# A change to a kernel

A Trainium2 kernel in raw Bass. Each change is traced through the code before it is run; then its result is given, and at the end why.

## The inputs

From the reference program:

~~~python
kernel_name = 'mk_xattn_ffn_d1_seqx_r2_228e2e'
~~~

The reference program's inputs, by name, type and shape:

~~~text
x: float32 [8, 1024, 1024]
ctx_2048: float32 [8, 64, 1024]
mask_BxS2_bk0: bool [8, 64]
L0_ffn_weight: float32 [1024, 1024]
L0_ffn_lora_A: float32 [8, 16, 1024]
L0_ffn_lora_B: float32 [8, 1024, 16]
L0_ffn_router_w: float32 [8, 1024]
~~~

## The kernel

This version passes the check below. Parts that the changes do not touch are left out, as marked.

~~~python
import concourse.bass as bass
from concourse import mybir
from contextlib import ExitStack
def xattn_lora_moe_kernel(
    nc: bass.Bass,
    x_in: bass.AP,
    xT_in: bass.AP,
    ctx_in: bass.AP,
    ctxT_in: bass.AP,
    mask_in: bass.AP,
    wT_in: bass.AP,
    bT_in: bass.AP,
    xn_dram: bass.AP,
    out: bass.AP,
):
    f32 = mybir.dt.float32
    f32r = mybir.dt.float32r
    u8 = mybir.dt.uint8
    u32 = mybir.dt.uint32
    ALU = mybir.AluOpType
    ACT = mybir.ActivationFunctionType
    AX = mybir.AxisListType
    P = 128
    NT, _, D = x_in.shape
    NB, M, _ = ctx_in.shape
    ER, O = bT_in.shape
    WC = wT_in.shape[2]
    LR = WC - O
    E = LR - ER
    R = ER // E
    C = D // P
    HC = C // 2
    H = 512
    TPB = NT // NB
    T2 = 2 * P
    XS = 4
    Q = 4
    QP = P // Q
    DQ = D // Q
    TS = 2
    QS = Q // TS
    EPS = 1e-5
    SCALING = 2.0
    SCALE = float(D) ** -0.5
    MASKED = 1e30
    assert D == 2 * H and O == 2 * H and M * 2 == P and ER == P and TPB % XS == 0
    SIDE = WC // 6 * 2
    W0 = O - 2 * SIDE
    GROUPS = [(0, W0 + LR), (W0 + LR, SIDE), (W0 + LR + SIDE, SIDE)]
    OUTS = [(0, W0), (W0, SIDE), (W0 + SIDE, SIDE)]
    G = len(GROUPS)
    WPARTS = 4
    CP = C // WPARTS
    def count(tile, per, more=0):
        b, j = tile
        return b * (TPB * per) + (j * per + more)
    def after(tile, n):
        return (tile[0], tile[1] + n)
    def exists(tile):
        return not isinstance(tile[0], int) or tile[0] * TPB + tile[1] < NT
    def slot(tile):
        return tile[1] % XS
    def pairs(tile, per, more=0):
        b, j = tile
        return b * (TPB // 2 * per) + (j // 2 * per + more)
    stack = ExitStack()
    with stack:
        def sb(name, shape, dt=f32):
            return stack.enter_context(nc.sbuf_tensor(name, shape, dt))
        def ps(name, shape):
            return stack.enter_context(nc.psum_tensor(name, shape, f32))
        def sem(name):
            return stack.enter_context(nc.semaphore(name))
# ... lines 74 to 79 left out
        ctx_hi = sb("ctx_hi", [P, D], f32r)
        ctx_lo = sb("ctx_lo", [P, D], f32r)
        ctx_raw = sb("ctx_raw", [P, D])
# ... lines 83 to 93 left out
        xT_raw = sb("xT_raw", [P, 2, C, T2])
        xT_hi = sb("xT_hi", [P, C, T2], f32r)
        xT_lo = sb("xT_lo", [P, C, T2], f32r)
        sT = sb("sT", [P, T2])
        x2T = sb("x2T", [P, C, P])
# ... lines 99 to 101 left out
        one_dth = sb("one_dth", [P, P])
        iota8 = sb("iota8", [P, E])
        neg_half = sb("neg_half", [P, 1])
        stats1 = sb("stats1", [P, 12])
        mean_var1 = sb("mean_var1", [P, 2])
        var_eps1 = sb("var_eps1", [P, 1])
        rstd1 = sb("rstd1", [P, 1])
        stats2 = sb("stats2", [P, 12])
        mean_var2 = sb("mean_var2", [P, 2])
        var_eps2 = sb("var_eps2", [P, 1])
        rstd2 = sb("rstd2", [P, 1])
# ... lines 113 to 123 left out
        top8 = sb("top8", [P, 8])
        top8_at = sb("top8_at", [P, 8], u32)
        top2_at = sb("top2_at", [P, 2])
        gate_num = sb("gate_num", [P, 2])
        gate_den = sb("gate_den", [P, 1])
        gate_inv = sb("gate_inv", [P, 1])
        gate = sb("gate", [P, 2])
        gate_a = sb("gate_a", [P, E])
        gate_b = sb("gate_b", [P, E])
        w_dense = sb("w_dense", [P, E])
        h = sb("h", [P, ER])
# ... lines 135 to 142 left out
        def base_bank(tile, g):
            return base_ps[g][tile[1] % len(base_ps[g])]
        def lr_ps(tile):
            return base_bank(tile, 0)[:, W0:W0 + LR]
        def half(t, i):
            return t[:, i * H:(i + 1) * H]
        def chunks(t, i):
            return t[:, i * HC:(i + 1) * HC, :].rearrange("p c n -> p (c n)")
        def c_half(t, i):
            return t[:, i * HC:(i + 1) * HC, :]
        def w_columns(t, g):
            c0, n = GROUPS[g]
            return t[:, :, c0:c0 + n]
        def w_part(t, g, r):
            return w_columns(t, g)[:, r * CP:(r + 1) * CP, :]
        def raw_part(g, r):
            return w_raw[g % 2][:, r * CP:(r + 1) * CP, 0:GROUPS[g][1]]
        x_loaded = [sem(f"x_loaded{s}") for s in range(XS)]
# ... lines 161 to 163 left out
        ctx_loaded = [sem(f"ctx_loaded{i}") for i in range(3)]
        w_loaded = [sem(f"w_loaded{g}") for g in range(G)]
        b_loaded = sem("b_loaded")
        CONSTANTS = E + 4
        constants_ready = sem("constants_ready")
        ident_zeroed = sem("ident_zeroed")
        waits_alone = sem("waits_alone")
        w_hi_done = [sem(f"w_hi_done{g}") for g in range(G)]
        w_split = [sem(f"w_split{g}") for g in range(G)]
# ... lines 173 to 179 left out
        ctx_hi_done = sem("ctx_hi_done")
        ctx_split = sem("ctx_split")
        mask_step = sem("mask_step")
        ln1_step = sem("ln1_step")
        rstd1_done = sem("rstd1_done")
        xT_hi_done = sem("xT_hi_done")
        xT_split = sem("xT_split")
        sT_done = sem("sT_done")
# ... lines 188 to 196 left out
        ln2_step = sem("ln2_step")
        rstd2_done = sem("rstd2_done")
# ... lines 199 to 205 left out
        x2T_split = sem("x2T_split")
        lr_done = sem("lr_done")
        router_step = sem("router_step")
        gate_exp_done = sem("gate_exp_done")
        h_done = sem("h_done")
# ... lines 211 to 214 left out
        FREE = 2 * G
        out_done = sem("out_done")
        block = stack.enter_context(nc.Block())
        def w_low(engine, g, r):
            engine.wait_ge(w_hi_done[g], r + 1)
            engine.tensor_tensor(w_part(w_lo, g, r), raw_part(g, r), w_part(w_hi, g, r).bitcast(f32),
                                 ALU.subtract).then_inc(w_split[g], 1)
        @block.sync
        def _(sp):
            def load_x(tile):
                b, j = tile
                sp.dma_start(x[:, slot(tile), :], x_in[b * TPB + j]).then_inc(x_loaded[slot(tile)], 16)
            def load_xT(tile):
                b, j = tile
                k = j // 2 % 2
                for i in range(2):
                    sp.dma_start(c_half(xT_raw[:, k], i), c_half(xT_in[b * (TPB // 2) + j // 2], i))\
                      .then_inc(xT_loaded[k][i], 16)
            def load_ctx(b):
                sp.dma_start(ctx_raw[0:M, :], ctx_in[b]).then_inc(ctx_loaded[0], 16)
                sp.dma_start(ctx_raw[M:P, :], ctx_in[b]).then_inc(ctx_loaded[1], 16)
                sp.dma_start(mask_raw[:, :], mask_in[b].partition_broadcast(P)).then_inc(ctx_loaded[2], 16)
            def load_w(g):
                c0, n = GROUPS[g]
                sp.dma_start(w_raw[g % 2][:, :, 0:n], wT_in[:, :, c0:c0 + n]).then_inc(w_loaded[g], 16)
            def load_ctxT(b):
                sp.dma_start(ctxT_raw[:, :, :], ctxT_in[b]).then_inc(ctxT_loaded, 16)
            def xn_out(tile):
                sp.wait_ge(xn_done, count(tile, 1, 1))
                sp.dma_start(xn_dram, xn[:, :]).then_inc(xn_stored, 16)
            def xq_in(tile):
                sp.wait_ge(xn_stored, count(tile, 16, 16))
                for a in range(Q):
                    sp.dma_start(xq[a * QP:(a + 1) * QP, :, :],
                                 xn_dram[:, a * DQ:(a + 1) * DQ].rearrange("(g n) e -> n g e", n=QP))\
                      .then_inc(xq_loaded, 16)
# ... lines 251 to 257 left out
            load_w(1)
            sp.dma_start(b_raw, bT_in).then_inc(b_loaded, 16)
            load_x((0, 2))
            xn_out((0, 0))
            xq_in((0, 0))
            sp.wait_ge(w_split[0], WPARTS)
            load_w(2)
            sp.wait_ge(xT_split, 2)
            load_xT((0, 4))
            sp.wait_ge(b_split, 1)
            load_x((0, 3))
            xn_out((0, 1))
            xq_in((0, 1))
            def step(tile):
                b, j = tile
                if exists(after(tile, 2)):
                    xn_out(after(tile, 2))
                sp.wait_ge(out_done, count(tile, G, FREE + G))
                sp.dma_start(out[b * TPB + j], x[:, slot(tile), :]).then_inc(stored[slot(tile)], 16)
                if exists(after(tile, 2)):
                    xq_in(after(tile, 2))
                if j % 2 == 1 and exists(after(tile, 5)):
                    sp.wait_ge(xT_split, pairs(after(tile, 1), 2, 2))
                    load_xT(after(tile, 5))
                if exists(after(tile, XS)):
                    sp.wait_ge(stored[slot(tile)], b * (16 * TPB // XS) + 16 * (j // XS + 1))
                    load_x(after(tile, XS))
                if j == 0 and exists((b, TPB)):
                    sp.wait_ge(ctx_split, b + 1)
                    sp.wait_ge(mask_step, b * 3 + 3)
                    load_ctx(b + 1)
                    sp.wait_ge(ctx_centred, b + 1)
                    load_ctxT(b + 1)
            with sp.Fori(0, NB - 1) as b:
# ... lines 292 to 295 left out
            for s in range(XS):
                sp.wait_ge(stored[s], 16 * NT // XS)
        @block.gpsimd
        def _(pool):
            pool.memset(ident[:, :], 0.0).then_inc(ident_zeroed, 1)
            pool.wait_ge(ident_zeroed, 1)
            pool.affine_select(out=ident[:, :], in_=ident[:, :], compare_op=ALU.not_equal, fill=1.0,
                               base=0, pattern=[[-1, P]], channel_multiplier=1).then_inc(constants_ready, 1)
            for e in range(E):
                pool.memset(iota8[:, e:e + 1], float(e)).then_inc(constants_ready, 1)
            pool.memset(gate_num[:, 0:1], 1.0).then_inc(constants_ready, 1)
            pool.memset(neg_half[:, :], -0.5).then_inc(constants_ready, 1)
            pool.wait_ge(constants_ready, CONSTANTS - 1)
            def rstd(tile, var_eps, out_, steps, done):
                pool.wait_ge(steps, count(tile, 4, 4))
                pool.tensor_tensor(out_[:, :], var_eps[:, :], neg_half[:, :], ALU.pow).then_inc(done, 1)
            def ctx_low(b):
                pool.wait_ge(ctx_hi_done, b + 1)
                pool.tensor_tensor(ctx_lo[:, :], ctx_raw[:, :], ctx_hi[:, :].bitcast(f32),
                                   ALU.subtract).then_inc(ctx_split, 1)
            def norm1(tile):
                rstd(tile, var_eps1, rstd1, ln1_step, rstd1_done)
            def norm2(tile):
                rstd(tile, var_eps2, rstd2, ln2_step, rstd2_done)
                pool.wait_ge(neg_mean2_done, count(tile, 1, 1))
                pool.wait_ge(rstd2_done, count(tile, 1, 1))
                pool.tensor_tensor(shift2[:, :], neg_mean2[:, :], rstd2[:, :], ALU.mult).then_inc(shift2_done, 1)
            def xT_low(tile, i):
                pool.wait_ge(xT_hi_done, pairs(tile, 2, i + 1))
                pool.tensor_tensor(c_half(xT_lo, i), c_half(xT_raw[:, tile[1] // 2 % 2], i),
                                   c_half(xT_hi, i).bitcast(f32), ALU.subtract).then_inc(xT_split, 1)
            def step(tile):
                b, j = tile
                if j == TPB - 2 and exists((b, TPB)):
                    ctx_low(b + 1)
                if j % 2 == 1 and exists(after(tile, 3)):
                    xT_low(after(tile, 3), 0)
                if exists(after(tile, 2)):
                    norm1(after(tile, 2))
                if j % 2 == 1 and exists(after(tile, 3)):
                    xT_low(after(tile, 3), 1)
                if exists(after(tile, 2)):
                    norm2(after(tile, 2))
            norm1((0, 0))
            ctx_low(0)
            for r in range(2, WPARTS):
                w_low(pool, 0, r)
            norm2((0, 0))
            norm1((0, 1))
            for i in range(2):
                xT_low((0, 2), i)
            pool.wait_ge(b_loaded, 16)
            pool.tensor_copy(b_hi[:, :], b_raw).then_inc(b_hi_done, 1)
            pool.wait_ge(b_hi_done, 1)
            pool.tensor_tensor(b_lo[:, :], b_raw, b_hi[:, :].bitcast(f32), ALU.subtract).then_inc(b_split, 1)
            norm2((0, 1))
            for r in range(WPARTS):
                w_low(pool, G - 1, r)
            with pool.Fori(0, NB - 1) as b:
                for j in range(TPB):
                    step((b, j))
            for j in range(TPB):
                step((NB - 1, j))
        @block.scalar
        def _(act):
            def ctxT_high(b):
                act.wait_ge(ctx_centred, b + 1)
                act.copy(ctxT[:, :, 0:M], ctxT_centred[:, :, :]).then_inc(ctxT_hi_done, 1)
            def ctx_high(b):
                act.wait_ge(ctx_loaded[0], b * 16 + 16)
                act.wait_ge(ctx_loaded[1], b * 16 + 16)
                act.wait_ge(readout_done, count((b, 0), 2))
                act.copy(ctx_hi[:, :], ctx_raw[:, :]).then_inc(ctx_hi_done, 1)
            def xT_high(tile, i):
                b, j = tile
                k = j // 2 % 2
                act.wait_ge(xT_loaded[k][i], b * (16 * TPB // 4) + 16 * (j // 4 + 1))
                act.wait_ge(sT_done, pairs(tile, 1))
                act.copy(c_half(xT_hi, i), c_half(xT_raw[:, k], i)).then_inc(xT_hi_done, 1)
            def sT_copy(tile):
                act.wait_ge(sT_done, pairs(tile, 1, 1))
                act.wait_ge(scores_done, count(tile, 1))
                act.copy(sT[:, :], s_ps[:, 0:T2]).then_inc(sT_copied, 1)
            def softmax_exp(tile):
                act.wait_ge(softmax_step, count(tile, 5, 3))
                act.wait_ge(e_split_done, count(tile, 1))
                act.wait_ge(x1_done, count(tile, 2))
                act.wait_ge(eT_done, count(tile, 1))
                act.activation(e_all[:, :], s_all[:, :], ACT.Exp, bias=neg_max[:, :],
                               accum_out=e_sum[:, :]).then_inc(exp_done, 1)
                act.activation(e_split[:, 0:M], s_all[:, :], ACT.Exp, bias=neg_max[:, :]).then_inc(exp_done, 1)
            def eT_copy(tile):
                act.wait_ge(eT_done, count(tile, 1, 1))
                act.wait_ge(readout_done, count(tile, 2))
                act.copy(eT[:, :], et_ps).then_inc(eT_copied, 1)
            def norm2(tile):
                act.wait_ge(shift2_done, count(tile, 1, 1))
                act.wait_ge(x2T_done, count(tile, TS))
                act.activation(xn[:, :], x[:, slot(tile), :], ACT.Identity, bias=shift2[:, :],
                               scale=rstd2[:, :]).then_inc(xn_done, 1)
            def x2T_high(tile):
                act.wait_ge(x2T_done, count(tile, TS, TS))
                for i in range(2):
                    act.copy(chunks(xT2_hi[:, tile[1] % 2], i), chunks(x2T, i)).then_inc(x2T_hi_done, 1)
            def gate_exp(tile):
                act.wait_ge(router_step, count(tile, 9, 1))
                act.activation(gate_num[:, 1:2], top8[:, 0:1], ACT.Exp, bias=top8[:, 1:2],
                               scale=-1.0).then_inc(gate_exp_done, 1)
            def hT_high(tile):
                act.wait_ge(hT_done, count(tile, 1, 1))
                act.copy(hT_hi[:, :], h_ps[:, 0:P]).then_inc(hT_hi_done, 1)
            def w_high(g, r):
                act.wait_ge(w_loaded[g], 16)
                act.copy(w_part(w_hi, g, r), raw_part(g, r)).then_inc(w_hi_done[g], 1)
            def step(tile):
                b, j = tile
                nxt, nxt2 = after(tile, 1), after(tile, 2)
                if exists(nxt):
                    norm2(nxt)
                if j % 2 == 1 and exists(after(tile, 3)):
                    for i in range(2):
                        xT_high(after(tile, 3), i)
                if j == TPB - 2 and exists((b, TPB)):
                    ctx_high(b + 1)
                gate_exp(tile)
                if j % 2 == 0 and exists(nxt2):
                    sT_copy(nxt2)
                if exists(nxt2):
                    softmax_exp(nxt2)
                if j == TPB - 3 and exists((b, TPB)):
                    ctxT_high(b + 1)
                hT_high(tile)
                if exists(nxt2):
                    eT_copy(nxt2)
                if exists(nxt):
                    x2T_high(nxt)
            act.wait_ge(constants_ready, CONSTANTS - 1)
            act.activation(one_dth[:, :], ident[:, :], ACT.Copy, bias=1.0 / D, scale=0.0).then_inc(constants_ready, 1)
            act.wait_ge(constants_ready, CONSTANTS)
            ctxT_high(0)
            for i in range(2):
                xT_high((0, 0), i)
            ctx_high(0)
            sT_copy((0, 0))
            softmax_exp((0, 0))
            w_high(0, 0)
            eT_copy((0, 0))
            for r in range(1, WPARTS):
                w_high(0, r)
            for i in range(2):
                xT_high((0, 2), i)
            norm2((0, 0))
            softmax_exp((0, 1))
            eT_copy((0, 1))
            x2T_high((0, 0))
            for g in range(1, G):
                for r in range(WPARTS):
                    w_high(g, r)
# ... lines 454 to 457 left out
                step((NB - 1, j))
        @block.vector
        def _(dve):
            def mask(b):
                dve.wait_ge(ctx_loaded[2], b * 16 + 16)
                dve.tensor_copy(mask_f[:, :], mask_raw[:, :]).then_inc(mask_step, 1)
                dve.wait_ge(mask_step, b * 3 + 1)
                dve.tensor_scalar(mask_bias[:, :], mask_f[:, :], -1.0, MASKED, ALU.add, ALU.mult)\
                   .then_inc(mask_step, 1)
                dve.reduce_max(any_valid[:, :], mask_f[:, :], AX.X).then_inc(mask_step, 1)
            def ctx_sum_chunks(b):
                dve.wait_ge(ctxT_loaded, b * 16 + 16)
                dve.tensor_reduce(out=ctx_sum[:, :], in_=ctxT_raw[:, :, :].rearrange("p c m -> p m c"), axis=AX.X,
                                  op=ALU.add).then_inc(ctx_sum_done, 1)
            def ctx_centre(b):
                dve.wait_ge(ctx_mean_done, b + 1)
                dve.tensor_tensor(ctxT_centred[:, :, :], ctxT_raw[:, :, :],
                                  h_ps[:, P:P + M].unsqueeze(1).to_broadcast([P, C, M]),
                                  ALU.subtract).then_inc(ctx_centred, 1)
            def ctxT_low(b):
                dve.wait_ge(ctxT_hi_done, b + 1)
                dve.tensor_tensor(ctxT[:, :, M:2 * M], ctxT_centred[:, :, :], ctxT[:, :, 0:M].bitcast(f32),
                                  ALU.subtract).then_inc(ctxT_split, 1)
            def norm_stats(tile, stats, mean_var, var_eps, steps, times):
                for i in range(2):
                    dve.bn_stats(stats[:, 6 * i:6 * i + 6], half(x[:, slot(tile), :], i)).then_inc(steps, 1)
                dve.wait_ge(steps, count(tile, 4, 2))
                dve.sem_inc(waits_alone, 1)
                dve.bn_aggr(mean_var[:, :], stats[:, :]).then_inc(steps, 1)
                dve.wait_ge(steps, count(tile, 4, 3))
                dve.tensor_scalar(var_eps[:, :], mean_var[:, 1:2], EPS, times, ALU.add, ALU.mult).then_inc(steps, 1)
            def norm1_stats(tile):
                b, j = tile
                dve.wait_ge(x_loaded[slot(tile)], b * (16 * TPB // XS) + 16 * (j // XS + 1))
                norm_stats(tile, stats1, mean_var1, var_eps1, ln1_step, SCALE ** -2)
            def xT_low(tile, i):
                dve.wait_ge(xT_hi_done, pairs(tile, 2, i + 1))
                dve.tensor_tensor(c_half(xT_lo, i), c_half(xT_raw[:, tile[1] // 2 % 2], i),
                                  c_half(xT_hi, i).bitcast(f32), ALU.subtract).then_inc(xT_split, 1)
            def softmax_scores(tile):
                b, j = tile
                if j % TPB == 0:
                    dve.wait_ge(mask_step, b * 3 + (j // TPB * 3 + 3))
                dve.wait_ge(rstd1_done, count(tile, 1, 1))
                dve.wait_ge(scores_done, count(tile, 1, 1))
                dve.scalar_tensor_tensor(out=s_part[:, :], in0=st_ps[:, M:2 * M], scalar=rstd1[:, :],
                                         in1=mask_bias[:, :], op0=ALU.mult, op1=ALU.add).then_inc(softmax_step, 1)
                dve.wait_ge(softmax_step, count(tile, 5, 1))
                dve.scalar_tensor_tensor(out=s_all[:, :], in0=st_ps[:, 0:M], scalar=rstd1[:, :],
                                         in1=s_part[:, :], op0=ALU.mult, op1=ALU.add).then_inc(softmax_step, 1)
                dve.wait_ge(softmax_step, count(tile, 5, 2))
                dve.tensor_reduce(out=neg_max[:, :], in_=s_all[:, :], axis=AX.X, op=ALU.max,
                                  negate=True).then_inc(softmax_step, 1)
            def softmax_split(tile):
                dve.wait_ge(exp_done, count(tile, 2, 2))
                dve.tensor_tensor(e_split[:, M:2 * M], e_all[:, :], e_split[:, 0:M].bitcast(f32),
                                  ALU.subtract).then_inc(e_split_done, 1)
                dve.reciprocal(e_inv[:, :], e_sum[:, :]).then_inc(softmax_step, 1)
                dve.wait_ge(softmax_step, count(tile, 5, 4))
                dve.tensor_tensor(e_scale[:, :], e_inv[:, :], any_valid[:, :], ALU.mult).then_inc(softmax_step, 1)
            def add_readout(tile):
                dve.wait_ge(softmax_step, count(tile, 5, 5))
                for i in range(2):
                    xh = half(x[:, slot(tile), :], i)
                    dve.wait_ge(readout_done, count(tile, 2, i + 1))
                    dve.scalar_tensor_tensor(out=xh, in0=half(ro_ps, i), scalar=e_scale[:, :], in1=xh,
                                             op0=ALU.mult, op1=ALU.add).then_inc(x1_done, 1)
            def norm2_stats(tile):
                dve.wait_ge(x1_done, count(tile, 2, 2))
                norm_stats(tile, stats2, mean_var2, var_eps2, ln2_step, 1.0)
                dve.tensor_scalar(neg_mean2[:, :], mean_var2[:, 0:1], -1.0, None, ALU.mult).then_inc(neg_mean2_done, 1)
            def x2_transposes(tile, i):
                dve.wait_ge(xq_loaded, count(tile, 16 * Q, 16 * Q))
                out_ = x2T[:, :, :].rearrange("p c (g n) -> p g c n", n=QP)
                dve.transpose(out_[:, i * QS:(i + 1) * QS],
                              xq[:, i * QS:(i + 1) * QS, :].rearrange("p g (c n) -> p g c n", n=QP)).then_inc(x2T_done, 1)
            def x2T_low(tile):
                k = tile[1] % 2
                for i in range(2):
                    dve.wait_ge(x2T_hi_done, count(tile, 2, i + 1))
                    dve.tensor_tensor(chunks(xT2_lo[:, k], i), chunks(x2T, i), chunks(xT2_hi[:, k], i).bitcast(f32),
                                      ALU.subtract).then_inc(x2T_split, 1)
            def router_top(tile):
                logits = lr_ps(tile)[:, ER:LR]
                dve.wait_ge(lr_done, count(tile, 1, 1))
                dve.sem_inc(waits_alone, 1)
                dve.max(top8[:, :], logits).then_inc(router_step, 1)
                dve.wait_ge(router_step, count(tile, 9, 1))
                dve.sem_inc(waits_alone, 1)
                dve.max_index(top8_at[:, :], top8[:, :], logits).then_inc(router_step, 1)
                dve.wait_ge(router_step, count(tile, 9, 2))
                dve.tensor_copy(top2_at[:, :], top8_at[:, 0:2]).then_inc(router_step, 1)
            def router_gate(tile):
                dve.wait_ge(gate_exp_done, count(tile, 1, 1))
                dve.tensor_scalar_add(gate_den[:, :], gate_num[:, 1:2], 1.0).then_inc(router_step, 1)
                dve.wait_ge(router_step, count(tile, 9, 4))
                dve.reciprocal(gate_inv[:, :], gate_den[:, :]).then_inc(router_step, 1)
                dve.wait_ge(router_step, count(tile, 9, 5))
                dve.tensor_scalar(gate[:, :], gate_num[:, :], gate_inv[:, :], SCALING, ALU.mult, ALU.mult)\
                   .then_inc(router_step, 1)
                dve.wait_ge(router_step, count(tile, 9, 6))
                dve.tensor_scalar(gate_a[:, :], iota8[:, :], top2_at[:, 0:1], gate[:, 0:1], ALU.is_equal, ALU.mult)\
                   .then_inc(router_step, 1)
                dve.tensor_scalar(gate_b[:, :], iota8[:, :], top2_at[:, 1:2], gate[:, 1:2], ALU.is_equal, ALU.mult)\
                   .then_inc(router_step, 1)
                dve.wait_ge(router_step, count(tile, 9, 8))
                dve.tensor_tensor(w_dense[:, :], gate_a[:, :], gate_b[:, :], ALU.add).then_inc(router_step, 1)
                dve.wait_ge(router_step, count(tile, 9, 9))
                dve.tensor_tensor(h[:, :].rearrange("p (e r) -> p e r", r=R),
                                  lr_ps(tile)[:, 0:ER].rearrange("p (e r) -> p e r", r=R),
                                  w_dense[:, :].unsqueeze(2).to_broadcast([P, E, R]),
                                  ALU.mult).then_inc(h_done, 1)
            def hT_low(tile):
                dve.wait_ge(hT_hi_done, count(tile, 1, 1))
                dve.tensor_tensor(hT_lo[:, :], h_ps[:, 0:P], hT_hi[:, :].bitcast(f32),
                                  ALU.subtract).then_inc(hT_split, 1)
            def add_base(tile, g):
                o0, n = OUTS[g]
                xg = x[:, slot(tile), o0:o0 + n]
                dve.wait_ge(base_done, count(tile, G, g + 1))
                dve.tensor_tensor(xg, base_bank(tile, g)[:, 0:n], xg, ALU.add).then_inc(out_done, 1)
            def step(tile):
                b, j = tile
                nxt, nxt2 = after(tile, 1), after(tile, 2)
                if exists(nxt2):
                    norm1_stats(nxt2)
                if j == TPB - 2 and exists((b, TPB)):
                    mask(b + 1)
                router_top(tile)
                if j == TPB - 3 and exists((b, TPB)):
                    ctx_centre(b + 1)
                router_gate(tile)
                if exists(nxt2):
                    softmax_scores(nxt2)
                if exists(nxt):
                    x2_transposes(nxt, 0)
                if exists(nxt2):
                    softmax_split(nxt2)
                if exists(nxt):
                    x2_transposes(nxt, 1)
                hT_low(tile)
                if j == TPB - 4 and exists((b, TPB)):
                    ctx_sum_chunks(b + 1)
                if j == TPB - 3 and exists((b, TPB)):
                    ctxT_low(b + 1)
                if exists(nxt):
                    x2T_low(nxt)
                if exists(nxt2):
                    add_readout(nxt2)
                    norm2_stats(nxt2)
                for g in range(G):
                    add_base(tile, g)
            dve.sem_inc(out_done, FREE)
            dve.wait_ge(constants_ready, CONSTANTS)
            ctx_sum_chunks(0)
            ctx_centre(0)
            ctxT_low(0)
            for i in range(2):
                xT_low((0, 0), i)
            norm1_stats((0, 0))
            mask(0)
            softmax_scores((0, 0))
            softmax_split((0, 0))
            w_low(dve, 0, 0)
            w_low(dve, 0, 1)
            add_readout((0, 0))
            norm2_stats((0, 0))
            norm1_stats((0, 1))
            softmax_scores((0, 1))
            softmax_split((0, 1))
            for i in range(TS):
# ... lines 629 to 640 left out
        def _(pe):
            def three(out_, a_hi, a_lo, w_h, w_l, start, stop, again=False):
                pe.matmul(out_, a_hi, w_h, start=start, stop=False, skip_group_check=again)
                pe.matmul(out_, a_hi, w_l, start=False, stop=False, skip_group_check=again)
                return pe.matmul(out_, a_lo, w_h, start=False, stop=stop, skip_group_check=again)
            def ctx_mean(b):
                pe.wait_ge(ctx_sum_done, b + 1)
                pe.matmul(h_ps[:, P:P + M], one_dth[:, :], ctx_sum[:, :], start=True, stop=True).then_inc(ctx_mean_done, 1)
            def pair_scores(tile):
                b, j = tile
                if j % TPB == 0:
                    pe.wait_ge(ctxT_split, b + j // TPB + 1)
                for c in range(C):
                    if c % HC == 0:
                        pe.wait_ge(xT_split, pairs(tile, 2, c // HC + 1))
                    pe.matmul(s_ps[:, 0:T2], ctxT[:, c, :], xT_hi[:, c, :], start=(c == 0), stop=False)
                    mm = pe.matmul(s_ps[:, 0:T2], ctxT[:, c, :], xT_lo[:, c, :], start=False, stop=(c == C - 1))
                mm.then_inc(sT_done, 1)
            def scores(tile):
                k = tile[1] % 2
                pe.wait_ge(sT_copied, pairs(tile, 1, 1))
                pe.wait_ge(x1_done, count(tile, 2))
                pe.transpose(st_ps, sT[:, k * P:(k + 1) * P], ident[:, :]).then_inc(scores_done, 1)
            def e_transpose(tile):
                pe.wait_ge(e_split_done, count(tile, 1, 1))
                pe.transpose(et_ps, e_split[:, :].bitcast(f32), ident[:, :]).then_inc(eT_done, 1)
            def readout(tile):
                b, j = tile
                if j % TPB == 0:
                    pe.wait_ge(ctx_split, b + j // TPB + 1)
                pe.wait_ge(eT_copied, count(tile, 1, 1))
                for i in range(2):
                    pe.matmul(half(ro_ps, i), eT[:, :], half(ctx_hi, i), start=True, stop=False)
                    pe.matmul(half(ro_ps, i), eT[:, :], half(ctx_lo, i), start=False, stop=True)\
                      .then_inc(readout_done, 1)
            def base(tile, g, chunks_):
                k = tile[1] % 2
                ps_ = base_bank(tile, g)[:, 0:GROUPS[g][1]]
                if chunks_[0] == 0:
                    if tile[1] == 0:
                        pe.wait_ge(w_split[g], WPARTS)
                    pe.wait_ge(out_done, count(tile, G, FREE - len(base_ps[g]) * G + g + 1))
                for c in chunks_:
                    if g == 0 and c % HC == 0:
                        pe.wait_ge(x2T_split, count(tile, 2, c // HC + 1))
                    mm = three(ps_, xT2_hi[:, k, c, :], xT2_lo[:, k, c, :], w_columns(w_hi, g)[:, c, :],
                               w_columns(w_lo, g)[:, c, :], c == 0, g == 0 and c == C - 1)
                if g == 0 and c == C - 1:
                    mm.then_inc(lr_done, 1)
            def h_transpose(tile):
                pe.wait_ge(h_done, count(tile, 1, 1))
                pe.transpose(h_ps[:, 0:P], h[:, :], ident[:, :]).then_inc(hT_done, 1)
            def lora_second(tile, g):
                o0, n = OUTS[g]
                if tile[1] == 0:
                    pe.wait_ge(b_split, 1)
                pe.wait_ge(hT_split, count(tile, 1, 1))
                three(base_bank(tile, g)[:, 0:n], hT_hi[:, :], hT_lo[:, :], b_hi[:, o0:o0 + n], b_lo[:, o0:o0 + n],
                      False, True, again=(g == 0)).then_inc(base_done, 1)
            def step(tile):
                b, j = tile
                nxt, nxt2 = after(tile, 1), after(tile, 2)
                base(tile, 0, range(C))
                if j == TPB - 3 and exists((b, TPB)):
                    ctx_mean(b + 1)
                if j % 2 == 0 and exists(nxt2):
                    pair_scores(nxt2)
                base(tile, 1, range(5))
                if exists(nxt2):
                    scores(nxt2)
                base(tile, 1, range(5, C))
                if j == TPB - 3 and exists((b, TPB)):
                    pe.wait_ge(ctx_centred, b + 2)
                base(tile, 2, range(1))
                h_transpose(tile)
                base(tile, 2, range(1, 3))
                if exists(nxt2):
                    e_transpose(nxt2)
                base(tile, 2, range(3, 5))
                if exists(nxt2):
                    readout(nxt2)
                base(tile, 2, range(5, C))
                for g in range(G):
                    lora_second(tile, g)
            pe.wait_ge(constants_ready, CONSTANTS)
            ctx_mean(0)
            pair_scores((0, 0))
# ... lines 728 to 738 left out
def kernel(x, ctx_2048, mask_BxS2_bk0, L0_ffn_weight, L0_ffn_lora_A, L0_ffn_lora_B, L0_ffn_router_w):
# ... lines 740 to 743 left out
    P = 128
    def by_contraction(a):
        n, d = a.shape
        return np.ascontiguousarray(a.T.reshape(d // P, P, n).transpose(1, 0, 2))
    def by_quadrants(a):
        n, d = a.shape
        return np.ascontiguousarray(a.T.reshape(4, d // P, P // 4, n).transpose(0, 2, 1, 3).reshape(P, d // P, n))
# ... lines 751 to 753 left out
    B, S, D = x.shape
    E, R, _ = lora_a.shape
    O = weight.shape[0]
# ... lines 757 to 767 left out
    args = [nc.dram_tensor(f"in_{n}", a.shape, mb.dt.from_np(a.dtype), kind="ExternalInput").ap()
            for n, a in arrays.items()]
    out = nc.dram_tensor("out", (B * S // P, P, O), mb.dt.float32, kind="ExternalOutput").ap()
    xn_dram = nc.dram_tensor("xn_dram", (P, D), mb.dt.float32, kind="Internal").ap()
# ... lines 772 to 775 left out
~~~

## The check

Each version is built for the chip and then run in the instruction-level simulator with its race detector on. The run must end, and the outputs must be finite and agree with the reference within bounds. A version can fail by a data race, a semaphore race, a deadlock, NaN or inf, wrong values, a read of memory that it has not written, or a refusal by the build. The simulator fills memory that was never written with NaN and refuses most reads of bytes that still belong to an earlier tile. The race detector takes semaphore waits and drains, with what follows from them, as order. Queue order serves between TensorE's matmuls and transposes, except in the row-tile case below; on another engine it does not order a compute instruction's write after an earlier compute instruction's read, whatever the distance. It also counts as data races, when nothing orders them, two engines on one PSUM bank and 32-partition quadrant, reads included; two matmuls from different row tiles of one tiling mode into one bank and quadrant; and two Pool instructions in which different Q7 cores both read or both write the same 16 partitions, the cores being counted from each operand's start partition. A wait on an engine's compute instruction covers its earlier compute instructions. Most reads of SBUF or PSUM bytes last written under another tensor's name are refused, padding included.

## Change 1, to the kernel above

~~~diff
--- before.py
+++ after.py
@@ -102,9 +102,8 @@
         one_dth = sb("one_dth", [P, P])
         iota8 = sb("iota8", [P, E])
         neg_half = sb("neg_half", [P, 1])
-        stats1 = sb("stats1", [P, 12])
-        mean_var1 = sb("mean_var1", [P, 2])
-        var_eps1 = sb("var_eps1", [P, 1])
+        neg_mean1 = sb("neg_mean1", [P, 1])
+        sum_sq1 = sb("sum_sq1", [P, 1])
         rstd1 = sb("rstd1", [P, 1])
         stats2 = sb("stats2", [P, 12])
         mean_var2 = sb("mean_var2", [P, 2])
@@ -124,11 +123,9 @@
         top8 = sb("top8", [P, 8])
         top8_at = sb("top8_at", [P, 8], u32)
         top2_at = sb("top2_at", [P, 2])
-        gate_num = sb("gate_num", [P, 2])
+        gate_num = sb("gate_num", [P, 1])
         gate_den = sb("gate_den", [P, 1])
         gate_inv = sb("gate_inv", [P, 1])
-        gate = sb("gate", [P, 2])
-        gate_a = sb("gate_a", [P, E])
         gate_b = sb("gate_b", [P, E])
         w_dense = sb("w_dense", [P, E])
         h = sb("h", [P, ER])
@@ -164,7 +161,7 @@
         ctx_loaded = [sem(f"ctx_loaded{i}") for i in range(3)]
         w_loaded = [sem(f"w_loaded{g}") for g in range(G)]
         b_loaded = sem("b_loaded")
-        CONSTANTS = E + 4
+        CONSTANTS = E + 3
         constants_ready = sem("constants_ready")
         ident_zeroed = sem("ident_zeroed")
         waits_alone = sem("waits_alone")
@@ -276,9 +273,9 @@
                 sp.dma_start(out[b * TPB + j], x[:, slot(tile), :]).then_inc(stored[slot(tile)], 16)
                 if exists(after(tile, 2)):
                     xq_in(after(tile, 2))
-                if j % 2 == 1 and exists(after(tile, 5)):
-                    sp.wait_ge(xT_split, pairs(after(tile, 1), 2, 2))
-                    load_xT(after(tile, 5))
+                if j % 2 == 0 and exists(after(tile, 6)):
+                    sp.wait_ge(xT_split, pairs(after(tile, 2), 2, 2))
+                    load_xT(after(tile, 6))
                 if exists(after(tile, XS)):
                     sp.wait_ge(stored[slot(tile)], b * (16 * TPB // XS) + 16 * (j // XS + 1))
                     load_x(after(tile, XS))
@@ -303,47 +300,27 @@
                                base=0, pattern=[[-1, P]], channel_multiplier=1).then_inc(constants_ready, 1)
             for e in range(E):
                 pool.memset(iota8[:, e:e + 1], float(e)).then_inc(constants_ready, 1)
-            pool.memset(gate_num[:, 0:1], 1.0).then_inc(constants_ready, 1)
             pool.memset(neg_half[:, :], -0.5).then_inc(constants_ready, 1)
             pool.wait_ge(constants_ready, CONSTANTS - 1)
-            def rstd(tile, var_eps, out_, steps, done):
-                pool.wait_ge(steps, count(tile, 4, 4))
-                pool.tensor_tensor(out_[:, :], var_eps[:, :], neg_half[:, :], ALU.pow).then_inc(done, 1)
-            def ctx_low(b):
-                pool.wait_ge(ctx_hi_done, b + 1)
-                pool.tensor_tensor(ctx_lo[:, :], ctx_raw[:, :], ctx_hi[:, :].bitcast(f32),
-                                   ALU.subtract).then_inc(ctx_split, 1)
             def norm1(tile):
-                rstd(tile, var_eps1, rstd1, ln1_step, rstd1_done)
+                pool.wait_ge(ln1_step, count(tile, 2, 2))
+                pool.scalar_tensor_tensor(out=rstd1[:, :], in0=sum_sq1[:, :], scalar=EPS * D, in1=neg_half[:, :],
+                                          op0=ALU.add, op1=ALU.pow).then_inc(rstd1_done, 1)
             def norm2(tile):
-                rstd(tile, var_eps2, rstd2, ln2_step, rstd2_done)
+                pool.wait_ge(ln2_step, count(tile, 4, 4))
+                pool.tensor_tensor(rstd2[:, :], var_eps2[:, :], neg_half[:, :], ALU.pow).then_inc(rstd2_done, 1)
                 pool.wait_ge(neg_mean2_done, count(tile, 1, 1))
                 pool.wait_ge(rstd2_done, count(tile, 1, 1))
                 pool.tensor_tensor(shift2[:, :], neg_mean2[:, :], rstd2[:, :], ALU.mult).then_inc(shift2_done, 1)
-            def xT_low(tile, i):
-                pool.wait_ge(xT_hi_done, pairs(tile, 2, i + 1))
-                pool.tensor_tensor(c_half(xT_lo, i), c_half(xT_raw[:, tile[1] // 2 % 2], i),
-                                   c_half(xT_hi, i).bitcast(f32), ALU.subtract).then_inc(xT_split, 1)
             def step(tile):
-                b, j = tile
-                if j == TPB - 2 and exists((b, TPB)):
-                    ctx_low(b + 1)
-                if j % 2 == 1 and exists(after(tile, 3)):
-                    xT_low(after(tile, 3), 0)
                 if exists(after(tile, 2)):
                     norm1(after(tile, 2))
-                if j % 2 == 1 and exists(after(tile, 3)):
-                    xT_low(after(tile, 3), 1)
-                if exists(after(tile, 2)):
                     norm2(after(tile, 2))
             norm1((0, 0))
-            ctx_low(0)
             for r in range(2, WPARTS):
                 w_low(pool, 0, r)
+            norm1((0, 1))
             norm2((0, 0))
-            norm1((0, 1))
-            for i in range(2):
-                xT_low((0, 2), i)
             pool.wait_ge(b_loaded, 16)
             pool.tensor_copy(b_hi[:, :], b_raw).then_inc(b_hi_done, 1)
             pool.wait_ge(b_hi_done, 1)
@@ -366,6 +343,17 @@
                 act.wait_ge(ctx_loaded[1], b * 16 + 16)
                 act.wait_ge(readout_done, count((b, 0), 2))
                 act.copy(ctx_hi[:, :], ctx_raw[:, :]).then_inc(ctx_hi_done, 1)
+            def norm1(tile):
+                b, j = tile
+                xs = x[:, slot(tile), :]
+                junk = x2T[:, :, :].rearrange("p c n -> p (c n)")
+                act.wait_ge(x_loaded[slot(tile)], b * (16 * TPB // XS) + 16 * (j // XS + 1))
+                act.wait_ge(rstd1_done, count(tile, 1))
+                if (b, j) not in ((0, 0), (0, 1)):
+                    act.wait_ge(x2T_split, count(tile, 2, -2))
+                act.activation(junk, xs, ACT.Identity, scale=-1.0 / D, accum_out=neg_mean1[:, :]).then_inc(ln1_step, 1)
+                act.wait_ge(ln1_step, count(tile, 2, 1))
+                act.activation(junk, xs, ACT.Square, bias=neg_mean1[:, :], accum_out=sum_sq1[:, :]).then_inc(ln1_step, 1)
             def xT_high(tile, i):
                 b, j = tile
                 k = j // 2 % 2
@@ -398,8 +386,8 @@
                 for i in range(2):
                     act.copy(chunks(xT2_hi[:, tile[1] % 2], i), chunks(x2T, i)).then_inc(x2T_hi_done, 1)
             def gate_exp(tile):
-                act.wait_ge(router_step, count(tile, 9, 1))
-                act.activation(gate_num[:, 1:2], top8[:, 0:1], ACT.Exp, bias=top8[:, 1:2],
+                act.wait_ge(router_step, count(tile, 7, 1))
+                act.activation(gate_num[:, :], top8[:, 0:1], ACT.Exp, bias=top8[:, 1:2],
                                scale=-1.0).then_inc(gate_exp_done, 1)
             def hT_high(tile):
                 act.wait_ge(hT_done, count(tile, 1, 1))
@@ -412,12 +400,14 @@
                 nxt, nxt2 = after(tile, 1), after(tile, 2)
                 if exists(nxt):
                     norm2(nxt)
+                if exists(nxt2):
+                    norm1(nxt2)
+                gate_exp(tile)
+                if j == TPB - 2 and exists((b, TPB)):
+                    ctx_high(b + 1)
                 if j % 2 == 1 and exists(after(tile, 3)):
                     for i in range(2):
                         xT_high(after(tile, 3), i)
-                if j == TPB - 2 and exists((b, TPB)):
-                    ctx_high(b + 1)
-                gate_exp(tile)
                 if j % 2 == 0 and exists(nxt2):
                     sT_copy(nxt2)
                 if exists(nxt2):
@@ -435,6 +425,7 @@
             ctxT_high(0)
             for i in range(2):
                 xT_high((0, 0), i)
+            norm1((0, 0))
             ctx_high(0)
             sT_copy((0, 0))
             softmax_exp((0, 0))
@@ -442,11 +433,12 @@
             eT_copy((0, 0))
             for r in range(1, WPARTS):
                 w_high(0, r)
-            for i in range(2):
-                xT_high((0, 2), i)
+            norm1((0, 1))
             norm2((0, 0))
             softmax_exp((0, 1))
             eT_copy((0, 1))
+            for i in range(2):
+                xT_high((0, 2), i)
             x2T_high((0, 0))
             for g in range(1, G):
                 for r in range(WPARTS):
@@ -458,6 +450,10 @@
                 step((NB - 1, j))
         @block.vector
         def _(dve):
+            def ctx_low(b):
+                dve.wait_ge(ctx_hi_done, b + 1)
+                dve.tensor_tensor(ctx_lo[:, :], ctx_raw[:, :], ctx_hi[:, :].bitcast(f32),
+                                  ALU.subtract).then_inc(ctx_split, 1)
             def mask(b):
                 dve.wait_ge(ctx_loaded[2], b * 16 + 16)
                 dve.tensor_copy(mask_f[:, :], mask_raw[:, :]).then_inc(mask_step, 1)
@@ -478,18 +474,6 @@
                 dve.wait_ge(ctxT_hi_done, b + 1)
                 dve.tensor_tensor(ctxT[:, :, M:2 * M], ctxT_centred[:, :, :], ctxT[:, :, 0:M].bitcast(f32),
                                   ALU.subtract).then_inc(ctxT_split, 1)
-            def norm_stats(tile, stats, mean_var, var_eps, steps, times):
-                for i in range(2):
-                    dve.bn_stats(stats[:, 6 * i:6 * i + 6], half(x[:, slot(tile), :], i)).then_inc(steps, 1)
-                dve.wait_ge(steps, count(tile, 4, 2))
-                dve.sem_inc(waits_alone, 1)
-                dve.bn_aggr(mean_var[:, :], stats[:, :]).then_inc(steps, 1)
-                dve.wait_ge(steps, count(tile, 4, 3))
-                dve.tensor_scalar(var_eps[:, :], mean_var[:, 1:2], EPS, times, ALU.add, ALU.mult).then_inc(steps, 1)
-            def norm1_stats(tile):
-                b, j = tile
-                dve.wait_ge(x_loaded[slot(tile)], b * (16 * TPB // XS) + 16 * (j // XS + 1))
-                norm_stats(tile, stats1, mean_var1, var_eps1, ln1_step, SCALE ** -2)
             def xT_low(tile, i):
                 dve.wait_ge(xT_hi_done, pairs(tile, 2, i + 1))
                 dve.tensor_tensor(c_half(xT_lo, i), c_half(xT_raw[:, tile[1] // 2 % 2], i),
@@ -524,7 +508,13 @@
                                              op0=ALU.mult, op1=ALU.add).then_inc(x1_done, 1)
             def norm2_stats(tile):
                 dve.wait_ge(x1_done, count(tile, 2, 2))
-                norm_stats(tile, stats2, mean_var2, var_eps2, ln2_step, 1.0)
+                for i in range(2):
+                    dve.bn_stats(stats2[:, 6 * i:6 * i + 6], half(x[:, slot(tile), :], i)).then_inc(ln2_step, 1)
+                dve.wait_ge(ln2_step, count(tile, 4, 2))
+                dve.sem_inc(waits_alone, 1)
+                dve.bn_aggr(mean_var2[:, :], stats2[:, :]).then_inc(ln2_step, 1)
+                dve.wait_ge(ln2_step, count(tile, 4, 3))
+                dve.tensor_scalar(var_eps2[:, :], mean_var2[:, 1:2], EPS, None, ALU.add).then_inc(ln2_step, 1)
                 dve.tensor_scalar(neg_mean2[:, :], mean_var2[:, 0:1], -1.0, None, ALU.mult).then_inc(neg_mean2_done, 1)
             def x2_transposes(tile, i):
                 dve.wait_ge(xq_loaded, count(tile, 16 * Q, 16 * Q))
@@ -542,31 +532,28 @@
                 dve.wait_ge(lr_done, count(tile, 1, 1))
                 dve.sem_inc(waits_alone, 1)
                 dve.max(top8[:, :], logits).then_inc(router_step, 1)
-                dve.wait_ge(router_step, count(tile, 9, 1))
+                dve.wait_ge(router_step, count(tile, 7, 1))
                 dve.sem_inc(waits_alone, 1)
                 dve.max_index(top8_at[:, :], top8[:, :], logits).then_inc(router_step, 1)
-                dve.wait_ge(router_step, count(tile, 9, 2))
+                dve.wait_ge(router_step, count(tile, 7, 2))
                 dve.tensor_copy(top2_at[:, :], top8_at[:, 0:2]).then_inc(router_step, 1)
             def router_gate(tile):
                 dve.wait_ge(gate_exp_done, count(tile, 1, 1))
-                dve.tensor_scalar_add(gate_den[:, :], gate_num[:, 1:2], 1.0).then_inc(router_step, 1)
-                dve.wait_ge(router_step, count(tile, 9, 4))
+                dve.tensor_scalar(gate_den[:, :], gate_num[:, :], 1.0, 1.0 / SCALING, ALU.add, ALU.mult)\
+                   .then_inc(router_step, 1)
+                dve.tensor_scalar(gate_b[:, :], iota8[:, :], top2_at[:, 1:2], gate_num[:, :], ALU.is_equal, ALU.mult)\
+                   .then_inc(router_step, 1)
+                dve.wait_ge(router_step, count(tile, 7, 4))
                 dve.reciprocal(gate_inv[:, :], gate_den[:, :]).then_inc(router_step, 1)
-                dve.wait_ge(router_step, count(tile, 9, 5))
-                dve.tensor_scalar(gate[:, :], gate_num[:, :], gate_inv[:, :], SCALING, ALU.mult, ALU.mult)\
-                   .then_inc(router_step, 1)
-                dve.wait_ge(router_step, count(tile, 9, 6))
-                dve.tensor_scalar(gate_a[:, :], iota8[:, :], top2_at[:, 0:1], gate[:, 0:1], ALU.is_equal, ALU.mult)\
-                   .then_inc(router_step, 1)
-                dve.tensor_scalar(gate_b[:, :], iota8[:, :], top2_at[:, 1:2], gate[:, 1:2], ALU.is_equal, ALU.mult)\
-                   .then_inc(router_step, 1)
-                dve.wait_ge(router_step, count(tile, 9, 8))
-                dve.tensor_tensor(w_dense[:, :], gate_a[:, :], gate_b[:, :], ALU.add).then_inc(router_step, 1)
-                dve.wait_ge(router_step, count(tile, 9, 9))
-                dve.tensor_tensor(h[:, :].rearrange("p (e r) -> p e r", r=R),
-                                  lr_ps(tile)[:, 0:ER].rearrange("p (e r) -> p e r", r=R),
-                                  w_dense[:, :].unsqueeze(2).to_broadcast([P, E, R]),
-                                  ALU.mult).then_inc(h_done, 1)
+                dve.wait_ge(router_step, count(tile, 7, 5))
+                dve.scalar_tensor_tensor(out=w_dense[:, :], in0=iota8[:, :], scalar=top2_at[:, 0:1], in1=gate_b[:, :],
+                                         op0=ALU.is_equal, op1=ALU.add).then_inc(router_step, 1)
+                dve.wait_ge(router_step, count(tile, 7, 7))
+                dve.scalar_tensor_tensor(out=h[:, :].rearrange("p (e r) -> p e r", r=R),
+                                         in0=lr_ps(tile)[:, 0:ER].rearrange("p (e r) -> p e r", r=R),
+                                         scalar=gate_inv[:, :],
+                                         in1=w_dense[:, :].unsqueeze(2).to_broadcast([P, E, R]),
+                                         op0=ALU.mult, op1=ALU.mult).then_inc(h_done, 1)
             def hT_low(tile):
                 dve.wait_ge(hT_hi_done, count(tile, 1, 1))
                 dve.tensor_tensor(hT_lo[:, :], h_ps[:, 0:P], hT_hi[:, :].bitcast(f32),
@@ -579,8 +566,9 @@
             def step(tile):
                 b, j = tile
                 nxt, nxt2 = after(tile, 1), after(tile, 2)
-                if exists(nxt2):
-                    norm1_stats(nxt2)
+                if j % 2 == 0 and exists(nxt2):
+                    for i in range(2):
+                        xT_low(nxt2, i)
                 if j == TPB - 2 and exists((b, TPB)):
                     mask(b + 1)
                 router_top(tile)
@@ -589,12 +577,12 @@
                 router_gate(tile)
                 if exists(nxt2):
                     softmax_scores(nxt2)
+                    softmax_split(nxt2)
+                if j == TPB - 2 and exists((b, TPB)):
+                    ctx_low(b + 1)
                 if exists(nxt):
-                    x2_transposes(nxt, 0)
-                if exists(nxt2):
-                    softmax_split(nxt2)
-                if exists(nxt):
-                    x2_transposes(nxt, 1)
+                    for i in range(TS):
+                        x2_transposes(nxt, i)
                 hT_low(tile)
                 if j == TPB - 4 and exists((b, TPB)):
                     ctx_sum_chunks(b + 1)
@@ -614,15 +602,14 @@
             ctxT_low(0)
             for i in range(2):
                 xT_low((0, 0), i)
-            norm1_stats((0, 0))
             mask(0)
             softmax_scores((0, 0))
             softmax_split((0, 0))
+            ctx_low(0)
             w_low(dve, 0, 0)
             w_low(dve, 0, 1)
             add_readout((0, 0))
             norm2_stats((0, 0))
-            norm1_stats((0, 1))
             softmax_scores((0, 1))
             softmax_split((0, 1))
             for i in range(TS):
@@ -705,21 +692,21 @@
                     ctx_mean(b + 1)
                 if j % 2 == 0 and exists(nxt2):
                     pair_scores(nxt2)
-                base(tile, 1, range(5))
+                base(tile, 1, range(4))
                 if exists(nxt2):
                     scores(nxt2)
-                base(tile, 1, range(5, C))
+                base(tile, 1, range(4, C))
                 if j == TPB - 3 and exists((b, TPB)):
                     pe.wait_ge(ctx_centred, b + 2)
                 base(tile, 2, range(1))
                 h_transpose(tile)
-                base(tile, 2, range(1, 3))
+                base(tile, 2, range(1, 4))
                 if exists(nxt2):
                     e_transpose(nxt2)
-                base(tile, 2, range(3, 5))
+                base(tile, 2, range(4, 6))
                 if exists(nxt2):
                     readout(nxt2)
-                base(tile, 2, range(5, C))
+                base(tile, 2, range(6, C))
                 for g in range(G):
                     lora_second(tile, g)
             pe.wait_ge(constants_ready, CONSTANTS)
~~~

### Trace

1. Inventory of the diff, in order.
 - SBUF: `stats1`, `mean_var1`, `var_eps1`, `gate`, `gate_a` go; `neg_mean1`, `sum_sq1` come; `gate_num` becomes [P, 1]. `CONSTANTS` = E + 3.
 - SP: the xT reload moves from odd j (tile+5) to even j (tile+6).
 - Pool: loses `ctx_low`, `xT_low`, one memset; `norm1` becomes `scalar_tensor_tensor`; prologue reordered.
 - ACT: gains `norm1` with scratch in `x2T`, semaphore `ln1_step` at 2 per tile; `gate_exp` uses 7 per tile; step and prologue reordered.
 - DVE: gains `ctx_low`, loses `norm1_stats`; `norm2_stats` inlined; router goes from 9 to 7 steps; step reordered.
 - PE: split points of `base` move.

2. Constants. Pool increments once for `affine_select`, E times for `iota8`, once for `neg_half`: E + 2 = `CONSTANTS - 1`. ACT adds one, giving E + 3. The waits agree.

3. Arithmetic of norm1. Identity with scale -1/D accumulates -mean. Square with that bias accumulates D·var. Pool forms (D·var + EPS·D)^-0.5. The old form was ((var + EPS)·D)^-0.5, since `SCALE ** -2` is D. The values agree. Operands are all SBUF, so Pool's lack of a PSUM port is not met.

4. Does the scratch write hit live `x2T`? Its shape C·P = D fits. ACT waits `x2T_split, count(tile, 2, -2)`: tile 2 waits for 2, tile 5 for 8, which is the completion of tile t-2's split (2 per tile). DVE's split waited for `x2T_hi_done`, so ACT's earlier copies are covered too. In the other direction, `x2_transposes(nxt)` follows `softmax_scores(nxt2)`, which waits `rstd1_done` t+3, hence both activations. In the prologue, tile 1 has no split wait, but no transpose has run yet: `x2_transposes` of tile 0 follows `softmax_scores((0, 1))`. Closed by those waits.

5. The two scratch writes and the statistics. `act.wait_ge(ln1_step, count(tile, 2, 1))` orders Square after Identity. `act.wait_ge(rstd1_done, count(tile, 1))` orders the next tile after Pool's read of `sum_sq1`, and Pool had waited for both ACT steps, so `neg_mean1` is free as well.

6. May Pool overwrite `rstd1` while DVE still reads the last one? For tile t+2, ACT waits for tile t's split, issued by DVE after `softmax_scores` of t+1 and after its waits. In the prologue, ACT's `norm1((0, 1))` follows `softmax_exp((0, 0))`, which waited for softmax step 3, itself after the second score step. Ordered.

7. xT traffic. Step 0 waits `xT_split` >= 4 and loads tile 6 into half 1, whose pair 1 is done at 4. Step 2 waits 6 and loads tile 8 into half 0, where pair 2 was. The old step 1 loaded the same tile 6, so the set is unchanged. DVE now splits pair 1 at step 0 and pair 2 at step 2; ACT makes the high halves in the prologue and step 1. `xT_high` waits for the previous pair's `sT_done`, and DVE waits for `xT_hi_done`, so PE's reads of `xT_lo` are closed too.

8. Context traffic. At j = TPB-2, ACT `ctx_high` waits for all of the old batch's readouts, which end in PE step TPB-3. DVE `ctx_low` follows, and PE `readout` waits for `ctx_split`. The reload waits for `ctx_split` too. No cycle: DVE's preceding `softmax_split` needs ACT's exp, which follows `ctx_high` without needing `ctx_low`. In the prologue `ctx_low(0)` precedes `add_readout`, which needs the readout.

9. Prologue deadlock? Pool waits for ACT's `w_high(0, 3)`, then `ln1_step` 4. ACT reaches both after `eT_copy((0, 0))`, which needs PE, DVE and Pool's `norm1((0, 0))`, and Pool issues that before these waits. `norm1((0, 1))` needs `rstd1_done` 1, already given. `norm2((0, 0))` needs Pool after DVE's `norm2_stats`. It flows.

10. Router steps. Per tile: max 1, max_index 2, copy of `top2_at` 3, `gate_den` 4, `gate_b` 5, `gate_inv` 6, `w_dense` 7. ACT waits for 1. `gate_inv` waits for 4, `w_dense` for 5, `h` for 7. Algebra: 2/(1+e) times (eq0 + e·eq1) is the old gate. The last waits fit.

11. Which wait puts `top2_at` before `gate_b`? The writer is `dve.tensor_copy(top2_at[:, :], top8_at[:, 0:2])`, step 3. The reader is `dve.tensor_scalar(gate_b[:, :], iota8[:, :], top2_at[:, 1:2], gate_num[:, :], ...)`. Between them stand `dve.wait_ge(gate_exp_done, count(tile, 1, 1))` and `gate_den`, and at j = TPB-3 also `ctx_centre`. For tile 0, ACT's exp waited for `router_step` >= 1, which covers only `max`. The wait for 4 comes after `gate_b`. For tile 5, ACT waits for 36 while the copy makes 38; the next DVE wait on this counter is for 39, again after the reader. The last tile has the same shape.

12. Does another chain reach step 3? `ctx_centre` waits `ctx_mean_done`, set by PE from an earlier `ctx_sum_done`; it does not cover the copy. PE and Pool wait on no router step. In the old code both mask builds came after the wait for step 6, which covered the copy. That wait went with `gate`.

13. Is queue order enough? The Trainium skill (VectorE: DVE Perf Modes) says that DVE's drain does not make a same-engine read-after-write safe, with a per-partition scalar operand as its measured case, and that a semaphore or one intervening DVE op removes the stale read. `gate_den` does intervene, so silicon may give the right number. The check, though, takes waits and drains as order and grants queue order to TensorE only. Under that rule the pair is unordered.

14. Remaining places. `gate_num` is rewritten by ACT only after `router_step` 7(t+1)+1, past both readers. The `h` instruction reads one PSUM tensor and two SBUF operands, and its bank awaits `lora_second`, which follows `h_done`. PE's new split points keep chunks 0..C-1 once each. The hidden PSUM layout is not guessed at. `(b, j) not in (...)` never meets j = 0 or 1 inside the loop, though how a runtime `b` compares is not shown.

15. Weighing: counts, values and slots hold. The one open pair is the write of `top2_at` and its read by `gate_b`, present on every tile from the first. The forecast is a data race reported on `top2_at`; the doubt is whether the detector credits the intervening instruction.

Verdict before the run: it fails with a data race (chance of passing: 27 in 100).

### Result

The version was refused by the build.

~~~text
ValueError: I-460: Engine Pool is invalid for TensorScalarPtr instruction. Must be DVE. A scalar_tensor_tensor runs only on the Vector engine (DVE), and the compiler refuses the program. Use nc.vector.scalar_tensor_tensor
  line 759, in kernel: xattn_lora_moe_kernel(nc, *args, xn_dram, out)
  line 295, in xattn_lora_moe_kernel: @block.gpsimd
  line 319, in _: norm1((0, 0))
  line 307, in norm1: pool.scalar_tensor_tensor(out=rstd1[:, :], in0=sum_sq1[:, :], scalar=EPS * D, in1=neg_half[:, :],
~~~

## Trying a fix

The message refuses Pool's `scalar_tensor_tensor`, a `TensorScalarPtr` instruction restricted to DVE, at line 307 through `norm1((0, 0))`. Change 1 replaced the supported Pool `tensor_tensor` power with it to fold in `EPS * D`. This is the only such Pool call printed. A repair must form `sum_sq1 + EPS * D`, then its -0.5 power. Two Pool `tensor_tensor` calls keep norm1 off DVE; they need a filled constant, an intermediate and a completion wait. The memset raises `CONSTANTS` from E + 3 to E + 4. The refusal also hides the pair of step 11: `gate_exp_done` covers router step 1, while the `top2_at` copy is step 3. A wait for 3 before `gate_den` orders `gate_b` after that copy, so it is supplied too.

~~~diff
--- before.py
+++ after.py
@@ -105,4 +105,6 @@
         neg_mean1 = sb("neg_mean1", [P, 1])
         sum_sq1 = sb("sum_sq1", [P, 1])
+        eps_d = sb("eps_d", [P, 1])
+        var_eps1 = sb("var_eps1", [P, 1])
         rstd1 = sb("rstd1", [P, 1])
         stats2 = sb("stats2", [P, 12])
@@ -162,5 +164,5 @@
         w_loaded = [sem(f"w_loaded{g}") for g in range(G)]
         b_loaded = sem("b_loaded")
-        CONSTANTS = E + 3
+        CONSTANTS = E + 4
         constants_ready = sem("constants_ready")
         ident_zeroed = sem("ident_zeroed")
@@ -179,4 +181,5 @@
         mask_step = sem("mask_step")
         ln1_step = sem("ln1_step")
+        var_eps1_done = sem("var_eps1_done")
         rstd1_done = sem("rstd1_done")
         xT_hi_done = sem("xT_hi_done")
@@ -302,9 +305,11 @@
                 pool.memset(iota8[:, e:e + 1], float(e)).then_inc(constants_ready, 1)
             pool.memset(neg_half[:, :], -0.5).then_inc(constants_ready, 1)
+            pool.memset(eps_d[:, :], EPS * D).then_inc(constants_ready, 1)
             pool.wait_ge(constants_ready, CONSTANTS - 1)
             def norm1(tile):
                 pool.wait_ge(ln1_step, count(tile, 2, 2))
-                pool.scalar_tensor_tensor(out=rstd1[:, :], in0=sum_sq1[:, :], scalar=EPS * D, in1=neg_half[:, :],
-                                          op0=ALU.add, op1=ALU.pow).then_inc(rstd1_done, 1)
+                pool.tensor_tensor(var_eps1[:, :], sum_sq1[:, :], eps_d[:, :], ALU.add).then_inc(var_eps1_done, 1)
+                pool.wait_ge(var_eps1_done, count(tile, 1, 1))
+                pool.tensor_tensor(rstd1[:, :], var_eps1[:, :], neg_half[:, :], ALU.pow).then_inc(rstd1_done, 1)
             def norm2(tile):
                 pool.wait_ge(ln2_step, count(tile, 4, 4))
@@ -540,4 +545,5 @@
             def router_gate(tile):
                 dve.wait_ge(gate_exp_done, count(tile, 1, 1))
+                dve.wait_ge(router_step, count(tile, 7, 3))
                 dve.tensor_scalar(gate_den[:, :], gate_num[:, :], 1.0, 1.0 / SCALING, ALU.add, ALU.mult)\
                    .then_inc(router_step, 1)
~~~

Pool keeps only `tensor_tensor` arithmetic. `var_eps1_done` orders add before power; the next add waits for ACT, which waited for `rstd1_done`. Pool's constants now total E + 3, ACT's one makes E + 4, and eight bytes per partition replace part of the removed storage. The router wait needs no later instruction. Remaining doubts are runtime `b` in the tuple comparison and left-out lines; a pass is more likely than not. Chance of passing: 76 in 100.

The patched version was refused by the build.

~~~text
ValueError: Cannot take boolean of RuntimeValue at compile time! Try & or | instead
  line 341, in xattn_lora_moe_kernel: @block.scalar
  line 453, in _: step((b, j))
  line 409, in step: norm1(nxt2)
  line 357, in norm1: if (b, j) not in ((0, 0), (0, 1)):
~~~

### A second try, on top of the first

The first refusal is gone: the build passes Pool's block and now stops in `@block.scalar`, so another fault that it hid shows. At line 453, inside the runtime loop, `step((b, j))` reaches ACT's `norm1(nxt2)`. There `(b, j) not in ((0, 0), (0, 1))` compares runtime `b` with 0 and asks Python for a boolean, which the message forbids. Change 1 added that test. Its purpose is to skip `x2T_split` only in the prologue calls for tiles 0 and 1. Steps pass `after(tile, 2)`, whose `j` is at least 2 and which keeps `b` unchanged, so the Python integer `j` alone separates the cases. A repair can test `j > 1`; the other printed branches test `j` or use `exists`, which checks the type first.

~~~diff
--- before.py
+++ after.py
@@ -355,5 +355,5 @@
                 act.wait_ge(x_loaded[slot(tile)], b * (16 * TPB // XS) + 16 * (j // XS + 1))
                 act.wait_ge(rstd1_done, count(tile, 1))
-                if (b, j) not in ((0, 0), (0, 1)):
+                if j > 1:
                     act.wait_ge(x2T_split, count(tile, 2, -2))
                 act.activation(junk, xs, ACT.Identity, scale=-1.0 / D, accum_out=neg_mean1[:, :]).then_inc(ln1_step, 1)
~~~

The branch now uses only a Python integer. Tiles 0 and 1 skip the wait; every step tile has `j` from 2 to TPB + 1 and keeps it, including the next batch's first tiles. The required count remains 2t - 2, so scratch ordering is unchanged. The remaining risk is the check itself, which has not yet run: a race on `x2T`, a router count or a left-out line could still show. Chance of passing: 80 in 100.

The patched version passed the check.

The pass confirms the repaired program as a whole under the check; it was not run on a chip. Both build refusals are cured. The second try named the other printed branches too narrowly: some test `g`, `c` or `chunks_[0]`, which are Python integers too. The `router_step` wait was never tested alone, so the race is not proven. It also holds `gate_den`, which does not read `top2_at`; directly before `gate_b` the same wait would leave that overlap. Pool norm1 stays off DVE at the price of one more instruction and a wait.

## Why change 1 failed

The first refusal rests on an engine rule that comes from the build's message. Before the change, Pool formed rstd1 with `tensor_tensor`, and DVE had already added the epsilon, so no Pool line needed a third operand.

The second refusal has its own rule, also from its message: a Python branch is decided while the kernel is built, so it cannot rest on a value known only at run time. Comparing the tuples starts with their first elements, so `b` is reached before `j` can settle the result. The starting kernel had no such test. Its `exists` asks `isinstance(tile[0], int)` before it calculates with the batch, and its other printed branches use Python integers.

The patch cures both faults: the sum and the power are still computed on Pool, and `j > 1` selects the same tiles that the tuple test meant.

On a chip. The build refuses this version, so no program exists and nothing reaches a chip.

The trace in hindsight. Step 3 left out the deciding question. It closed the new Pool instruction with "Operands are all SBUF, so Pool's lack of a PSUM port is not met". That is true of the operands' memory, but the step assumed that Pool has the instruction. In the starting kernel every printed `scalar_tensor_tensor` is a `dve.` call, while Pool's printed arithmetic is `tensor_tensor`. That contrast made the engine the open question, and knowledge of the build's rule would settle it.

Step 14 came near the second refusal with "how a runtime `b` compares is not shown", and then left it. `exists` shows that a batch index may be no `int`, which was a reason to carry the doubt into the forecast.

Steps 11 to 13 named a further pair, `gate_b` reading `top2_at` before any wait on step 3. The order they describe stands in the failing code, but the build stopped first, so no run tests it. The patched version does not have it, because `dve.wait_ge(router_step, count(tile, 7, 3))` stands ahead of both readers. Step 15 ranked only this pair, so a refusal by the build had no place in the forecast.

To carry over. When a change gives an engine a kind of instruction that it did not issue before, check that the engine accepts it, as well as where its operands lie; by this build's message `scalar_tensor_tensor` must be on DVE. When it adds a Python `if`, check that no runtime loop value decides it.
